# A change to a kernel

A Trainium2 kernel in raw Bass. Each change is traced through the code before it is run; then its result is given, and at the end why.

## The inputs

From the reference program:

~~~python
kernel_name = 'mk_macaron_d1_jaxref_r8_9f1245'
~~~

The reference program's inputs, by name, type and shape:

~~~text
L0_attn_hidden_states: float32 [16, 256, 128]
L0_attn_rel_pos: float32 [1]
L0_attn_Wq: float32 [128, 128]
L0_attn_Wk: float32 [128, 128]
L0_attn_Wv: float32 [128, 128]
L0_attn_Wo: float32 [128, 128]
L0_ffn_router_w: float32 [128, 8]
L0_ffn_router_b: float32 [8]
L0_ffn_W1: float32 [8, 128, 512]
L0_ffn_b1: float32 [8, 512]
L0_ffn_W2: float32 [8, 512, 128]
L0_ffn_b2: float32 [8, 128]
~~~

## The kernel

This version passes the check below. Parts that the changes do not touch are left out, as marked.

~~~python
from contextlib import ExitStack
import concourse.bass as bass
from concourse import mybir
FP32 = mybir.dt.float32
FP32R = mybir.dt.float32r
BF16 = mybir.dt.bfloat16
I32 = mybir.dt.int32
U32 = mybir.dt.uint32
ALU = mybir.AluOpType
ACT = mybir.ActivationFunctionType
AXX = mybir.AxisListType.X
SEQS, SEQ_LEN, D = 16, 256, 128
EXPERTS, FF = 8, 512
HEADS = 8
HEAD_DIM = D // HEADS
EPS = 1e-5
TILE = 128
ROWS = SEQS * SEQ_LEN
ROW_TILES = ROWS // TILE
PAIR = SEQ_LEN // TILE
PAIRS = ROW_TILES // PAIR
TOP_K = 2
PICKS = TOP_K * ROW_TILES
# ... lines 24 to 29 stand in the diff
                      ("before", TILE), ("column", TILE), ("tile_base", PICKS),
                      ("head_rows", HEADS), ("low_first", EXPERTS), ("partition", 1)):
# ... lines 32 to 35 left out
    def __init__(self, c, turn=None, unroll=1):
        self.c, self.turn, self.unroll = c, turn, unroll
# ... lines 38 to 40 left out
    def after(self, k):
        return Step(self.c + k, self.turn, self.unroll)
    def within(self, count):
        return self.turn is not None or 0 <= self.c < count
    def slot(self, ring):
        return self.c % ring
    def round(self, ring):
        return self.c // ring if self.turn is None else self.turn * (self.unroll // ring) + self.c // ring
def wait_step(eng, sem, step, per=1):
    if step.turn is None and step.c < 0:
        return
    eng.wait_ge(sem, (step.n + 1) * per)
def wait_slot(eng, sems, step, per=16):
    if step.turn is None and step.c < 0:
        return
    ring = len(sems)
    eng.wait_ge(sems[step.slot(ring)], (step.round(ring) + 1) * per)
def run_steps(eng, count, unroll, lag, lead, body, group=None, tail=0):
# ... lines 59 to 70 left out
def build(nc, x_in, router_w, router_b, W1, b1, W2, b2, Wq, Wk, Wv, Wo, consts_in, score_decay_in, out):
    ctx = ExitStack()
    with ctx:
        def sb(name, shape, dt=FP32):
            return ctx.enter_context(nc.sbuf_tensor(name, shape, dt))
        def psum(name, width):
            return ctx.enter_context(nc.psum_tensor(name, [TILE, width], FP32))
        def sem(name):
            return ctx.enter_context(nc.semaphore(name))
        def sems(names, suffix):
            return {n: sem(f"{n}_{suffix}") for n in names.split()}
# ... lines 82 to 87 stand in the diff
        const = {n: consts[:, a:b] for n, (a, b) in CONST_COLUMNS.items()}
        score_decay = sb("score_decay", [TILE, HEADS * TILE])
        w_q = sb("w_q", [D, D])
        w_kv = sb("w_kv", [D, 2 * D])
        w_o = sb("w_o", [D, D])
        w_router = sb("w_router", [D, TILE])
        bias_router = sb("bias_router", [TILE, EXPERTS])
        w1_high = sb("w1_high", [D, EXPERTS * FF], FP32R)
        w1_low = sb("w1_low", [D, EXPERTS * FF], FP32R)
        w1_raw = sb("w1_raw", [D, EXPERTS * FF])
        w2 = sb("w2", [TILE, EXPERTS * FF_CHUNKS * D])
        bias1 = sb("bias1", [TILE, EXPERTS * FF])
        bias2 = sb("bias2", [TILE, EXPERTS * FF])
        before_bf = sb("before_bf", [TILE, TILE], BF16)
# ... lines 102 to 114 stand in the diff
        def per_expert(name, dt=FP32):
            return sb(name, [TILE, ROW_TILES, EXPERTS], dt)
# ... lines 117 to 128 left out
        ends = sb("ends", [TILE, EXPERTS + 1])
        shift = sb("shift", [TILE, EXPERTS])
        place = per_expert("place")
# ... lines 132 to 152 stand in the diff
        hidden = sb("hidden", [TILE, 2, FF])
# ... lines 154 to 160 stand in the diff
        k_first = sb("k_first", [TILE, 2, D])
        V_STEP = TILE + HEAD_DIM
        v_blocks = sb("v_blocks", [TILE, 2, PAIR, HEADS * V_STEP])
        state = sb("state", [D, 2, D])
        weights = sb("weights", [TILE, PAIR, HEADS * TILE])
# ... lines 166 to 169 left out
        bank4, bank5, bank6, bank7 = (psum(f"bank{i}", 512) for i in range(4, 8))
        ps_scores = [bank01, bank23]
        ps_got_t = [bank01[:, 0:TILE], bank01[:, 512:512 + TILE]]
# ... lines 173 to 194 stand in the diff
        WEIGHTS_READY = [att["weights_ready0"], att["weights_ready1"]]
        def x_pair(step):
            return x[:, bass.ds(step.n * (PAIR * D), PAIR * D)]
# ... lines 198 to 206 stand in the diff
              .then_inc(weights_loaded, 16)
# ... lines 208 to 213 stand in the diff
                             .rearrange("(t p) d -> p t d", p=TILE),
                             norm[:, which, b.slot(2), :].rearrange("p (t d) -> p t d", d=D))\
                  .then_inc(rows_stored[f][b.slot(2)], 16)
            def store_result(f, j):
# ... lines 218 to 303 stand in the diff
                act.wait_ge(route[f]["gap_ready"], 1)
                nc.scalar.activation(gap_exp[:, :], gap[:, :], ACT.Exp).then_inc(route[f]["exp_ready"], 1)
            def split_high(f, j):
                wait_step(act, expert[f]["got_t_ps"], j)
                wait_step(act, expert[f]["hidden_ps"], j.after(-2))
                nc.scalar.activation(got_high[:, j.slot(2), :], ps_got_t[j.slot(2)], ACT.Copy)\
                  .then_inc(expert[f]["high_ready"], 1)
# ... lines 311 to 320 left out
            def copy_queries(b):
                u = b.slot(2)
# ... lines 323 to 331 stand in the diff
                wait_step(act, att["o_ps"], b)
                wait_step(act, att["proj_ps"], b.after(-1))
                nc.scalar.activation(o_t[:, :], bank7[:, 0:SEQ_LEN], ACT.Copy).then_inc(att["o_ready"], 1)
            def middle(s):
                if s.after(1).within(PAIRS):
# ... lines 337 to 368 stand in the diff
                nc.vector.memset(wait_carrier[:, :], 0.0)
            def take_stats(s, b, which):
# ... lines 371 to 374 left out
                last.then_inc(s["stats_done"], 1)
                wait_step(dve, s["stats_done"], b)
                carry_wait()
                for t in range(PAIR):
# ... lines 379 to 400 stand in the diff
                    logits[:, bass.ds(b.n * PAIR, PAIR), :],
                    ps.rearrange("p (t c) -> p t c", t=PAIR)[:, :, 0:EXPERTS],
# ... lines 403 to 412 stand in the diff
            def route_rows(f):
                r = route[f]
                done = [0]
                def link(ins):
                    done[0] += 1
                    ins.then_inc(r["chain"], 1)
                    dve.wait_ge(r["chain"], done[0])
# ... lines 420 to 463 left out
                    link(nc.vector.tensor_reduce(place_f[:, k, :], ranked[:, :, :], AXX, ALU.add))
                link(nc.vector.tensor_copy(place_i[:, :], place_f[:, :, :].rearrange("p k t -> p (k t)")))
# ... lines 466 to 505 stand in the diff
                    expert_offset[0:1, bass.ds(first.n, count)], engines=[mybir.EngineType.DVE], min_val=0,
# ... lines 507 to 540 left out
            def run_experts(f):
                offsets.clear()
# ... lines 543 to 550 stand in the diff
                    for t in range(PAIR):
                        row = x[:, bass.ds((b.n * PAIR + t) * D, D)]
                        nc.vector.scalar_tensor_tensor(row, back[:, u, k, t, :],
# ... lines 554 to 575 stand in the diff
                  .then_inc(att["state_ready"], 1)
            def add_projection(b):
                wait_step(dve, att["proj_ps"], b)
                nc.vector.tensor_tensor(x_pair(b), x_pair(b), bank7[:, SEQ_LEN:2 * SEQ_LEN], ALU.add)\
# ... lines 580 to 622 stand in the diff
            def transpose_norm(s, b, which, ps):
                wait_step(pe, s["norm_ready"], b)
                for t in range(PAIR):
                    last = nc.tensor.transpose(ps[:, t * TILE:(t + 1) * TILE],
                                               norm[:, which, b.slot(2), t * D:(t + 1) * D], identity)
                last.then_inc(s["norm_t_ps"], 1)
            def router(s, b, ps):
                wait_step(pe, s["norm_t_ready"], b)
                for t in range(PAIR):
                    last = nc.tensor.matmul(ps[:, t * TILE:(t + 1) * TILE],
                                            norm_t[:, 1, b.slot(2), t * TILE:(t + 1) * TILE], w_router[:, :],
                                            start=True, stop=True)
                last.then_inc(s["logits_ps"], 1)
# ... lines 636 to 702 left out
            def expert_step(f, s):
# ... lines 704 to 708 left out
                    second_product(f, s)
# ... lines 710 to 716 stand in the diff
            def project(b):
                u = b.slot(2)
                wait_step(pe, att["norm_t_ready"], b)
                wait_step(pe, att["state_ready"], b.after(-1))
# ... lines 721 to 726 left out
            def make_state(b):
                u = b.slot(2)
                wait_step(pe, att["kv_ready"], b)
                nc.tensor.matmul(bank5[:, 3 * D:4 * D], k_first[:, u, :], v_diagonal(u, 0), start=True, stop=True)\
                  .then_inc(att["state_ps"], 1)
            def score(b, c):
# ... lines 733 to 740 left out
                last.then_inc(SCORES_PS[c], 1)
            def mix_values(b):
                u = b.slot(2)
                wait_step(pe, att["x_ready"], b.after(-1))
                for c in range(PAIR):
# ... lines 746 to 751 stand in the diff
                        last = nc.tensor.matmul(bank7[:, c * TILE:(c + 1) * TILE],
# ... lines 753 to 755 left out
                last.then_inc(att["o_ps"], 1)
            def project_out(b):
                wait_step(pe, att["o_ready"], b)
                for c in range(PAIR):
                    last = nc.tensor.matmul(bank7[:, SEQ_LEN + c * D:SEQ_LEN + (c + 1) * D],
# ... lines 761 to 789 stand in the diff
    import numpy as np
# ... lines 791 to 793 left out
    scale = float(HEAD_DIM) ** -0.5
    parts = {
        "identity": np.eye(TILE),
        "same_head": head[:, None] == head[None, :],
        "query_decay": scale * gamma[head][:, None] ** (i[None, :] + 1),
# ... lines 799 to 808 stand in the diff
        table[:, a:b] = parts[name]
# ... lines 810 to 812 left out
def kernel(L0_attn_hidden_states, L0_attn_rel_pos, L0_attn_Wq, L0_attn_Wk, L0_attn_Wv, L0_attn_Wo,
# ... lines 814 to 826 left out
    ins = [nc.dram_tensor(n, a.shape, mybir.dt.from_np(a.dtype), kind="ExternalInput").ap()
# ... lines 828 to 831 left out
~~~

## The check

Each version is built for the chip and then run in the instruction-level simulator with its race detector on. The run must end, and the outputs must be finite and agree with the reference within bounds. A version can fail by a data race, a semaphore race, a deadlock, NaN or inf, wrong values, a read of memory that it has not written, or a refusal by the build. The simulator fills memory that was never written with NaN and refuses most reads of bytes that still belong to an earlier tile.

## Change 1, to the kernel above

~~~diff
--- before.py
+++ after.py
@@ -24,6 +24,8 @@
 FF_CHUNKS = FF // TILE
 SLOT_TILES = PICKS + EXPERTS
 FAR_BELOW = -3.0e38
+AHEAD = 7
+NOWHERE = float(1 << 20)
 CONST_COLUMNS = {}
 _at = 0
 for _name, _width in (("identity", TILE), ("same_head", D), ("query_decay", TILE), ("key_decay", D),
@@ -82,6 +84,7 @@
         def ring(name, count):
             return [sem(f"{name}_{i}") for i in range(count)]
         norm_rows = nc.dram_tensor("norm_rows", (ROWS, D), FP32, kind="Internal").ap()
+        pick_rows = nc.dram_tensor("pick_rows", (TOP_K * ROWS, D), FP32, kind="Internal").ap()
         slot_rows = nc.dram_tensor("slot_rows", (SLOT_TILES * TILE, D), FP32, kind="Internal").ap()
         x = sb("x_rows", [TILE, ROW_TILES * D])
         consts = sb("consts", [TILE, CONST_WIDTH])
@@ -102,13 +105,14 @@
         ones_bf = sb("ones_bf", [TILE, TILE], BF16)
         ones_row = sb("ones_row", [TILE, EXPERTS * ROW_TILES])
         column_bf = sb("column_bf", [TILE, TILE], BF16)
-        tile_base_bf = sb("tile_base_bf", [TILE, PICKS], BF16)
         wait_carrier = sb("wait_carrier", [TILE, 1])
         stats = sb("stats", [TILE, 2, 2, PAIR, 6])
         moments = sb("moments", [TILE, 2, 2, PAIR, 2])
         var_eps = sb("var_eps", [TILE, 2, 2, PAIR])
-        deviation = sb("deviation", [TILE, 2, 2, PAIR])
+        inv_var = sb("inv_var", [TILE, 2, 2, PAIR])
+        neg_mean = sb("neg_mean", [TILE, 2, 2, PAIR])
         inv_dev = sb("inv_dev", [TILE, 2, 2, PAIR])
+        offset_dev = sb("offset_dev", [TILE, 2, 2, PAIR])
         norm = sb("norm", [TILE, 2, 2, PAIR * D])
         norm_t = sb("norm_t", [D, 2, 2, PAIR * TILE])
         logits = sb("logits", [TILE, ROW_TILES, EXPERTS])
@@ -132,21 +136,23 @@
         place_f = sb("place_f", [TILE, TOP_K, ROW_TILES])
         place_i = sb("place_i", [TILE, PICKS], I32)
         place_part_i = sb("place_part_i", [TILE, 2, PICKS], I32)
-        place_part_bf = sb("place_part_bf", [TILE, 2, PICKS], BF16)
+        place_part = sb("place_part", [TILE, 2, PICKS])
         gap = sb("gap", [TILE, ROW_TILES])
         gap_exp = sb("gap_exp", [TILE, ROW_TILES])
         gap_sum = sb("gap_sum", [TILE, ROW_TILES])
         gate = sb("gate", [TILE, TOP_K, ROW_TILES])
         low_hot = sb("low_hot", [TILE, 2, 4, TILE], BF16)
-        high_hot = sb("high_hot", [TILE, 2, 4, SLOT_TILES], BF16)
         high_value = sb("high_value", [TILE, 2, 4, 2 * SLOT_TILES], BF16)
         slot_row_f = sb("slot_row_f", [TILE, SLOT_TILES])
-        slot_row = sb("slot_row", [TILE, SLOT_TILES], U32)
+        slot_row_sum = sb("slot_row_sum", [TILE, SLOT_TILES])
+        slot_row_i = sb("slot_row_i", [TILE, SLOT_TILES], I32)
+        spare = sb("spare", [TILE, SLOT_TILES])
+        slot_table = sb("slot_table", [TILE, SLOT_TILES + AHEAD, 2], U32)
         past_end = sb("past_end", [TILE, SLOT_TILES, EXPERTS - 1])
         tile_start = sb("tile_start", [TILE, SLOT_TILES])
         tile_expert_f = sb("tile_expert_f", [TILE, SLOT_TILES])
         expert_offset = sb("expert_offset", [TILE, SLOT_TILES], I32)
-        row_index = sb("row_index", [TILE, 4], U32)
+        row_index = sb("row_index", [TILE, 4 * 2], U32)
         got = sb("got", [TILE, 4, D])
         got_high = sb("got_high", [D, 2, TILE], FP32R)
         got_low = sb("got_low", [D, 2, TILE], FP32R)
@@ -154,7 +160,7 @@
         hidden_t = sb("hidden_t", [TILE, 2, FF])
         result = sb("result", [TILE, 4, D])
         back_index = sb("back_index", [TILE, 2 * PAIR * TOP_K], U32)
-        back = sb("back", [TILE, 2, TOP_K, PAIR, D])
+        back = sb("back", [TILE, 4, TOP_K, PAIR, D])
         q_blocks = w1_raw[:, :].rearrange("p (u h i) -> p u h i", u=2, h=HEADS)
         k_t = sb("k_t", [D, 2, SEQ_LEN])
         q_later = sb("q_later", [D, 2, TILE])
@@ -173,22 +179,24 @@
         ps_hidden = [bank23[:, 0:512], bank23[:, 512:1024]]
         ps_hidden_t = [bank4, bank5]
         ps_result = [bank6[:, 0:D], bank7[:, 0:D]]
-        consts_loaded, weights_loaded, x_loaded = sem("consts_loaded"), sem("weights_loaded"), sem("x_loaded")
-        consts_ready, w1_split, zeroed = sem("consts_ready"), sem("w1_split"), sem("zeroed")
+        consts_loaded, router_loaded, weights_loaded = sem("consts_loaded"), sem("router_loaded"), sem("weights_loaded")
+        x_loaded, x_rest_loaded = sem("x_loaded"), sem("x_rest_loaded")
+        consts_ready, w1_high_ready, w1_low_ready = sem("consts_ready"), sem("w1_high_ready"), sem("w1_low_ready")
+        router_zeroed, table_zeroed, v_zeroed = sem("router_zeroed"), sem("table_zeroed"), sem("v_zeroed")
         w1_loaded = sem("w1_loaded")
-        prep = [sems("stats_done moments_done var_ready dev_ready inv_ready norm_ready norm_t_ps norm_t_ready "
+        prep = [sems("stats_done moments_done var_ready inv_ready dev_ready offset_ready norm_ready norm_t_ps "
+                     "norm_t_ready "
                      "logits_ps logits_ready", f"prep{f}") for f in range(2)]
         rows_stored = [ring(f"rows_stored_prep{f}", 2) for f in range(2)]
-        route = [sems("chain picked ranks_ps gap_ready exp_ready hot_low hot_high hot_ready table_ps "
-                      "places_ready table_ready", f"route{f}") for f in range(2)]
+        route = [sems("chain picked ranks_ps gap_ready exp_ready hot_ready table_ps rows_ready experts_ready", f"route{f}") for f in range(2)]
         expert = [sems("index_copied got_t_ps high_ready low_ready hidden_ps hidden_ready hidden_t_ps "
                        "hidden_t_ready result_ps result_ready", f"ffn{f}") for f in range(2)]
         gathered = [ring(f"gathered_ffn{f}", 4) for f in range(2)]
         result_stored = [ring(f"result_stored_ffn{f}", 4) for f in range(2)]
-        back_gathered = [ring(f"back_gathered{f}", 2) for f in range(2)]
+        back_gathered, back_loaded = ring("back_gathered", 2), ring("back_loaded", 4)
         comb = [sems("index_copied first_added added", f"back{f}") for f in range(2)]
-        att = sems("stats_done moments_done var_ready dev_ready inv_ready norm_ready norm_t_ps norm_t_ready "
-                   "qkv_ps q_ready k_ready kv_ready state_ps state_ready scores_ps0 scores_ps1 weights_ready0 "
+        att = sems("stats_done moments_done var_ready inv_ready dev_ready offset_ready norm_ready norm_t_ps "
+                   "norm_t_ready qkv_ps k_ready kv_ready q_later_ready state_ps state_ready scores_ps0 scores_ps1 weights_ready0 "
                    "weights_ready1 o_ps o_ready proj_ps x_ready", "att")
         out_stored = ring("out_stored", 2)
         SCORES_PS = [att["scores_ps0"], att["scores_ps1"]]
@@ -198,9 +206,13 @@
         block = ctx.enter_context(nc.Block())
         @block.sync
         def _(sp):
-            sp.dma_start(consts[:, :], consts_in).then_inc(consts_loaded, 16)
-            sp.dma_start(x[:, :].rearrange("p (t d) -> p t d", d=D),
-                         x_in.rearrange("b (t p) d -> p (b t) d", p=TILE)).then_inc(x_loaded, 16)
+            def rows_of(a, b):
+                return x_in[a:b, :, :].rearrange("b (t p) d -> p (b t) d", p=TILE)
+            sp.dma_start(x[:, 0:4 * PAIR * D].rearrange("p (t d) -> p t d", d=D), rows_of(0, 4)).then_inc(x_loaded, 16)
+            sp.dma_start(x[:, 4 * PAIR * D:].rearrange("p (t d) -> p t d", d=D), rows_of(4, SEQS))\
+              .then_inc(x_rest_loaded, 16)
+            sp.dma_start(w1_raw[:, :].rearrange("p (e f) -> p e f", e=EXPERTS), W1.rearrange("e p f -> p e f"))\
+              .then_inc(w1_loaded, 16)
             sp.dma_start(w2[:, :].rearrange("p (e c d) -> p e c d", e=EXPERTS, c=FF_CHUNKS),
                          W2.rearrange("e (c p) d -> p e c d", p=TILE)).then_inc(weights_loaded, 16)
             sp.dma_start(bias1[:, :], b1.rearrange("e f -> (e f)").partition_broadcast(TILE))\
@@ -208,6 +220,9 @@
             sp.dma_start(bias2[:, :].rearrange("p (e f) -> p e f", e=EXPERTS)[:, :, 0:D],
                          b2.rearrange("e d -> (e d)").partition_broadcast(TILE)
                            .rearrange("p (e d) -> p e d", e=EXPERTS)).then_inc(weights_loaded, 16)
+            for w, source in ((w_q[:, :], Wq), (w_kv[:, 0:D], Wk), (w_kv[:, D:2 * D], Wv), (w_o[:, :], Wo),
+                              (score_decay[:, :], score_decay_in)):
+                sp.dma_start(w, source).then_inc(weights_loaded, 16)
             def store_norm(f, b, which):
                 wait_step(sp, prep[f]["norm_ready"], b)
                 sp.dma_start(norm_rows[bass.ds(b.n * (PAIR * TILE), PAIR * TILE), :]
@@ -218,86 +233,142 @@
                 wait_step(sp, expert[f]["result_ready"], j)
                 sp.dma_start(slot_rows[bass.ds(j.n * TILE, TILE), :], result[:, j.slot(4), :])\
                   .then_inc(result_stored[f][j.slot(4)], 16)
+            def load_back(b):
+                wait_step(sp, comb[1]["added"], b.after(-4), PAIR)
+                for k in range(TOP_K):
+                    sp.dma_start(back[:, b.slot(4), k, :, :],
+                                 pick_rows.rearrange("(k t p) d -> k p t d", k=TOP_K, p=TILE)
+                                 [k][:, bass.ds(b.n * PAIR, PAIR), :]).then_inc(back_loaded[b.slot(4)], 16)
             def store_out(b):
                 wait_step(sp, comb[1]["added"], b, PAIR)
                 sp.dma_start(out[bass.ds(b.n, 1), :, :].rearrange("b (t p) d -> p (b t) d", p=TILE),
                              x_pair(b).rearrange("p (t d) -> p t d", d=D)).then_inc(out_stored[b.slot(2)], 16)
-            for f in range(2):
-                run_steps(sp, PAIRS, 2, 0, 0, lambda b: store_norm(f, b, 1))
-                run_steps(sp, SLOT_TILES, 4, 0, 0, lambda j: store_result(f, j))
-            run_steps(sp, PAIRS, 2, 0, 0, store_out)
+            def last_step(b):
+                if b.after(3).within(PAIRS):
+                    load_back(b.after(3))
+                if b.within(PAIRS):
+                    store_out(b)
+            run_steps(sp, PAIRS, 2, 0, 0, lambda b: store_norm(0, b, 1))
+            run_steps(sp, SLOT_TILES, 4, 0, 0, lambda j: store_result(0, j))
+            run_steps(sp, PAIRS, 2, 0, 0, lambda b: store_norm(1, b, 1))
+            for s in range(4):
+                sp.wait_ge(result_stored[1][s], SLOT_TILES // 4 * 16)
+            run_steps(sp, PAIRS, 4, 0, 3, last_step)
             for s in range(2):
                 sp.wait_ge(out_stored[s], PAIRS // 2 * 16)
         @block.gpsimd
         def _(pool):
-            nc.gpsimd.memset(v_blocks[:, :, :, :].rearrange("p a b c -> p (a b c)"), 0.0).then_inc(zeroed, 1)
+            nc.gpsimd.memset(slot_table[:, :, :].rearrange("p j c -> p (j c)"), 0).then_inc(table_zeroed, 1)
+            nc.gpsimd.memset(v_blocks[:, :, :, :].rearrange("p a b c -> p (a b c)"), 0.0).then_inc(v_zeroed, 1)
+            pool.wait_ge(w1_high_ready, 1)
+            nc.gpsimd.tensor_tensor(w1_low[:, :], w1_raw[:, :], w1_high[:, :].bitcast(FP32), ALU.subtract)\
+              .then_inc(w1_low_ready, 1)
             def copy_row_index(f, j):
-                nc.gpsimd.tensor_copy(row_index[:, j.slot(4):j.slot(4) + 1], slot_row[:, bass.ds(j.n, 1)])\
+                nc.gpsimd.tensor_copy(row_index[:, j.slot(4) * 2:j.slot(4) * 2 + 2],
+                                      slot_table[:, bass.ds(j.n, 1), :].rearrange("p a c -> p (a c)"))\
                   .then_inc(expert[f]["index_copied"], 1)
             def gather_tile(f, j):
-                wait_step(pool, expert[f]["index_copied"], j)
-                wait_step(pool, expert[f]["got_t_ps"], j.after(-4))
-                if j.after(1).within(SLOT_TILES):
-                    wait_slot(pool, gathered[f], j.after(1 - 4))
-                    copy_row_index(f, j.after(1))
+                n = j.slot(4) * 2
                 nc.gpsimd.indirect_dma_start(
                     out=got[:, j.slot(4), :], out_offset=None, in_=norm_rows,
-                    in_offset=bass.IndirectOffsetOnAxis(ap=row_index[:, j.slot(4):j.slot(4) + 1], axis=0))\
+                    in_offset=bass.IndirectOffsetOnAxis(ap=row_index[:, n:n + 1], axis=0))\
                   .then_inc(gathered[f][j.slot(4)], 16)
-            def copy_back_index(f, b):
+            def gather_step(j):
+                wait_step(pool, expert[0]["index_copied"], j)
+                wait_step(pool, expert[0]["got_t_ps"], j.after(-4))
+                if j.after(1).within(SLOT_TILES):
+                    wait_slot(pool, gathered[0], j.after(1 - 4))
+                    copy_row_index(0, j.after(1))
+                gather_tile(0, j)
+            def gather_scatter_step(j):
+                done = j.after(-AHEAD)
+                wait_step(pool, expert[1]["index_copied"], j)
+                if j.within(SLOT_TILES):
+                    wait_step(pool, expert[1]["got_t_ps"], j.after(-4))
+                if done.within(SLOT_TILES):
+                    wait_step(pool, expert[1]["result_ready"], done)
+                if j.after(1).within(SLOT_TILES + AHEAD):
+                    if j.after(1 - 4).within(SLOT_TILES):
+                        wait_slot(pool, gathered[1], j.after(1 - 4))
+                    wait_slot(pool, result_stored[1], done.after(1 - 4))
+                    copy_row_index(1, j.after(1))
+                if j.within(SLOT_TILES):
+                    gather_tile(1, j)
+                if done.within(SLOT_TILES):
+                    n = j.slot(4) * 2 + 1
+                    nc.gpsimd.indirect_dma_start(
+                        out=pick_rows, out_offset=bass.IndirectOffsetOnAxis(ap=row_index[:, n:n + 1], axis=0),
+                        in_=result[:, done.slot(4), :], in_offset=None, bounds_check=TOP_K * ROWS - 1,
+                        oob_is_err=False).then_inc(result_stored[1][done.slot(4)], 16)
+            def copy_back_index(b):
                 u = b.slot(2)
                 nc.gpsimd.tensor_copy(
                     back_index[:, u * 4:u * 4 + 4].rearrange("p (k t) -> p k t", k=TOP_K),
                     place_i[:, :].bitcast(U32).rearrange("p (k t) -> p k t", k=TOP_K)
-                    [:, :, bass.ds(b.n * PAIR, PAIR)]).then_inc(comb[f]["index_copied"], 1)
-            def gather_back(f, b):
+                    [:, :, bass.ds(b.n * PAIR, PAIR)]).then_inc(comb[0]["index_copied"], 1)
+            def gather_back(b):
                 u = b.slot(2)
-                wait_step(pool, comb[f]["index_copied"], b)
-                wait_step(pool, comb[f]["added"], b.after(-2), PAIR)
+                wait_step(pool, comb[0]["index_copied"], b)
+                wait_step(pool, comb[0]["added"], b.after(-2), PAIR)
                 if b.after(1).within(PAIRS):
-                    wait_slot(pool, back_gathered[f], b.after(1 - 2), 16 * 4)
-                    copy_back_index(f, b.after(1))
+                    wait_slot(pool, back_gathered, b.after(1 - 2), 16 * 4)
+                    copy_back_index(b.after(1))
                 for k in range(TOP_K):
                     for t in range(PAIR):
                         n = u * 4 + k * PAIR + t
                         nc.gpsimd.indirect_dma_start(
                             out=back[:, u, k, t, :], out_offset=None, in_=slot_rows,
                             in_offset=bass.IndirectOffsetOnAxis(ap=back_index[:, n:n + 1], axis=0))\
-                          .then_inc(back_gathered[f][u], 16)
-            for f in range(2):
-                pool.wait_ge(route[f]["table_ready"], 1)
+                          .then_inc(back_gathered[u], 16)
+            def table_and_rows(f):
+                pool.wait_ge(route[f]["rows_ready"], 1)
                 for s in range(2):
                     pool.wait_ge(rows_stored[f][s], PAIRS // 2 * 16)
-                copy_row_index(f, Step(0))
-                run_steps(pool, SLOT_TILES, 4, 0, 1, lambda j: gather_tile(f, j) if j.within(SLOT_TILES) else None)
-                for s in range(4):
-                    pool.wait_ge(result_stored[f][s], SLOT_TILES // 4 * 16)
-                copy_back_index(f, Step(0))
-                run_steps(pool, PAIRS, 2, 0, 1, lambda b: gather_back(f, b) if b.within(PAIRS) else None)
+            table_and_rows(0)
+            copy_row_index(0, Step(0))
+            run_steps(pool, SLOT_TILES, 4, 0, 0, gather_step, tail=1)
+            for s in range(4):
+                pool.wait_ge(result_stored[0][s], SLOT_TILES // 4 * 16)
+            copy_back_index(Step(0))
+            run_steps(pool, PAIRS, 2, 0, 0, gather_back, tail=1)
+            table_and_rows(1)
+            copy_row_index(1, Step(0))
+            run_steps(pool, SLOT_TILES, 4, 8, 0, lambda j: gather_scatter_step(j)
+                      if j.within(SLOT_TILES + AHEAD) else None)
         @block.scalar
         def _(act):
-            act.dma_start(w_q[:, :], Wq).then_inc(weights_loaded, 16)
-            act.dma_start(w_kv[:, 0:D], Wk).then_inc(weights_loaded, 16)
-            act.dma_start(w_kv[:, D:2 * D], Wv).then_inc(weights_loaded, 16)
-            act.dma_start(w_o[:, :], Wo).then_inc(weights_loaded, 16)
-            act.dma_start(score_decay[:, :], score_decay_in).then_inc(weights_loaded, 16)
-            act.wait_ge(zeroed, 2)
-            act.dma_start(w_router[:, 0:EXPERTS], router_w).then_inc(consts_loaded, 16)
-            act.dma_start(bias_router[:, :], router_b.partition_broadcast(TILE)).then_inc(consts_loaded, 16)
-            act.dma_start(w1_raw[:, :].rearrange("p (e f) -> p e f", e=EXPERTS),
-                          W1.rearrange("e p f -> p e f")).then_inc(w1_loaded, 16)
-            def sqrt_pair(s, b, which):
-                wait_step(act, s["var_ready"], b)
-                nc.scalar.activation(deviation[:, which, b.slot(2), :], var_eps[:, which, b.slot(2), :],
-                                     ACT.Sqrt).then_inc(s["dev_ready"], 1)
+            act.dma_start(consts[:, :], consts_in).then_inc(consts_loaded, 16)
+            act.wait_ge(router_zeroed, 1)
+            act.dma_start(w_router[:, 0:EXPERTS], router_w).then_inc(router_loaded, 16)
+            act.dma_start(bias_router[:, :], router_b.partition_broadcast(TILE)).then_inc(router_loaded, 16)
+            def normalise(s, b, which, reader, stored=None):
+                u = b.slot(2)
+                wait_step(act, s["inv_ready"], b)
+                nc.scalar.activation(inv_dev[:, which, u, :], inv_var[:, which, u, :], ACT.Sqrt)\
+                  .then_inc(s["dev_ready"], 1)
+                wait_step(act, s["dev_ready"], b)
+                for t in range(PAIR):
+                    last = nc.scalar.activation(offset_dev[:, which, u, t:t + 1], neg_mean[:, which, u, t:t + 1],
+                                                ACT.Copy, scale=inv_dev[:, which, u, t:t + 1])
+                last.then_inc(s["offset_ready"], 1)
+                wait_step(act, s["offset_ready"], b)
+                wait_step(act, reader, b.after(-2))
+                if stored is not None:
+                    wait_slot(act, stored, b.after(-2))
+                for t in range(PAIR):
+                    last = nc.scalar.activation(norm[:, which, u, t * D:(t + 1) * D],
+                                                x[:, bass.ds((b.n * PAIR + t) * D, D)], ACT.Identity,
+                                                bias=offset_dev[:, which, u, t:t + 1],
+                                                scale=inv_dev[:, which, u, t:t + 1])
+                last.then_inc(s["norm_ready"], 1)
             def copy_norm_t(s, b, which, ps, readers):
                 wait_step(act, s["norm_t_ps"], b)
                 wait_step(act, readers, b.after(-2))
                 nc.scalar.activation(norm_t[:, which, b.slot(2), :], ps, ACT.Copy)\
                   .then_inc(s["norm_t_ready"], 1)
             def first_prep(b):
-                if b.after(2).within(PAIRS):
-                    sqrt_pair(prep[0], b.after(2), 1)
+                if b.after(1).within(PAIRS):
+                    normalise(prep[0], b.after(1), 1, prep[0]["norm_t_ps"], rows_stored[0])
                 if b.within(PAIRS):
                     copy_norm_t(prep[0], b, 1, (bank6, bank7)[b.slot(2)][:, 0:SEQ_LEN], prep[0]["logits_ps"])
             def exp_gap(f):
@@ -323,9 +394,8 @@
                 wait_step(act, att["qkv_ps"], b)
                 wait_step(act, SCORES_PS[1], b.after(-2))
                 for h in range(HEADS):
-                    last = nc.scalar.activation(q_blocks[:, u, h, :], bank4[:, 0:SEQ_LEN], ACT.Copy,
-                                                scale=const["head_rows"][:, h:h + 1])
-                last.then_inc(att["q_ready"], 1)
+                    nc.scalar.activation(q_blocks[:, u, h, :], bank4[:, 0:SEQ_LEN], ACT.Copy,
+                                         scale=const["head_rows"][:, h:h + 1])
                 nc.scalar.activation(k_t[:, u, :], bank4[:, SEQ_LEN:2 * SEQ_LEN], ACT.Copy)\
                   .then_inc(att["k_ready"], 1)
             def copy_o(b):
@@ -337,32 +407,32 @@
                     copy_norm_t(att, s.after(1), 0, bank6[:, 0:SEQ_LEN], att["qkv_ps"])
                     copy_queries(s.after(1))
                 if s.after(2).within(PAIRS):
-                    sqrt_pair(att, s.after(2), 0)
+                    normalise(att, s.after(2), 0, att["norm_t_ps"])
                 if s.within(PAIRS):
                     copy_o(s)
-                    sqrt_pair(prep[1], s, 1)
+                if s.after(-2).within(PAIRS):
+                    copy_norm_t(prep[1], s.after(-2), 1, bank6[:, SEQ_LEN:2 * SEQ_LEN], prep[1]["logits_ps"])
                 if s.after(-1).within(PAIRS):
-                    copy_norm_t(prep[1], s.after(-1), 1, bank6[:, SEQ_LEN:2 * SEQ_LEN], prep[1]["logits_ps"])
-            act.wait_ge(consts_loaded, 48)
-            run_steps(act, PAIRS, 2, 0, 2, first_prep)
+                    normalise(prep[1], s.after(-1), 1, prep[1]["norm_t_ps"], rows_stored[1])
+            run_steps(act, PAIRS, 2, 0, 1, first_prep)
             act.wait_ge(w1_loaded, 16)
-            nc.scalar.activation(w1_high[:, :], w1_raw[:, :], ACT.Copy).then_inc(w1_split, 1)
+            nc.scalar.activation(w1_high[:, :], w1_raw[:, :], ACT.Copy).then_inc(w1_high_ready, 1)
             exp_gap(0)
             run_steps(act, SLOT_TILES, 4, 0, 4, lambda s: expert_step(0, s))
-            run_steps(act, PAIRS, 2, 1, 2, middle)
+            act.wait_ge(w1_low_ready, 1)
+            run_steps(act, PAIRS, 2, 2, 2, middle)
             exp_gap(1)
             run_steps(act, SLOT_TILES, 4, 0, 4, lambda s: expert_step(1, s))
         @block.vector
         def _(dve):
-            nc.vector.memset(w_router[:, :], 0.0).then_inc(zeroed, 1)
+            nc.vector.memset(w_router[:, :], 0.0).then_inc(router_zeroed, 1)
             nc.vector.memset(ones_bf[:, :], 1.0)
             nc.vector.memset(ones_row[:, :], 1.0)
             nc.vector.memset(total[:, 0:1], 0.0)
             nc.vector.memset(ends[:, 0:1], 0.0)
-            dve.wait_ge(consts_loaded, 48)
+            dve.wait_ge(consts_loaded, 16)
             nc.vector.tensor_copy(before_bf[:, :], const["before"])
             nc.vector.tensor_copy(column_bf[:, :], const["column"])
-            nc.vector.tensor_copy(tile_base_bf[:, :], const["tile_base"])
             nc.vector.tensor_scalar(tile_start[:, :], const["column"][:, 0:SLOT_TILES], float(TILE), None, ALU.mult)\
               .then_inc(consts_ready, 1)
             def carry_wait():
@@ -379,22 +449,12 @@
                     last = nc.vector.bn_aggr(moments[:, which, u, t, :], stats[:, which, u, t, :])
                 last.then_inc(s["moments_done"], 1)
                 wait_step(dve, s["moments_done"], b)
+                nc.vector.tensor_scalar(neg_mean[:, which, u, :], moments[:, which, u, :, 0], -1.0, None, ALU.mult)
                 nc.vector.tensor_scalar(var_eps[:, which, u, :], moments[:, which, u, :, 1], EPS, None, ALU.add)\
                   .then_inc(s["var_ready"], 1)
-            def normalise(s, b, which, reader, stored=None):
-                u = b.slot(2)
-                wait_step(dve, s["dev_ready"], b)
-                nc.vector.reciprocal(inv_dev[:, which, u, :], deviation[:, which, u, :]).then_inc(s["inv_ready"], 1)
-                wait_step(dve, s["inv_ready"], b)
-                wait_step(dve, reader, b.after(-2))
-                if stored is not None:
-                    wait_slot(dve, stored, b.after(-2))
-                for t in range(PAIR):
-                    last = nc.vector.tensor_scalar(norm[:, which, u, t * D:(t + 1) * D],
-                                                   x[:, bass.ds((b.n * PAIR + t) * D, D)],
-                                                   moments[:, which, u, t, 0:1], inv_dev[:, which, u, t:t + 1],
-                                                   ALU.subtract, ALU.mult)
-                last.then_inc(s["norm_ready"], 1)
+                wait_step(dve, s["var_ready"], b)
+                wait_step(dve, s["norm_ready"], b.after(-2))
+                nc.vector.reciprocal(inv_var[:, which, u, :], var_eps[:, which, u, :]).then_inc(s["inv_ready"], 1)
             def add_router_bias(s, b, ps):
                 wait_step(dve, s["logits_ps"], b)
                 nc.vector.tensor_tensor(
@@ -403,10 +463,10 @@
                     bias_router[:, :].unsqueeze(1).to_broadcast([TILE, PAIR, EXPERTS]), ALU.add)\
                   .then_inc(s["logits_ready"], 1)
             def first_prep(b):
+                if b.turn is None and b.c + 2 == 4:
+                    dve.wait_ge(x_rest_loaded, 16)
                 if b.after(2).within(PAIRS):
                     take_stats(prep[0], b.after(2), 1)
-                if b.after(1).within(PAIRS):
-                    normalise(prep[0], b.after(1), 1, prep[0]["norm_t_ps"], rows_stored[0])
                 if b.after(-1).within(PAIRS):
                     add_router_bias(prep[0], b.after(-1),
                                     (bank6, bank7)[b.after(-1).slot(2)][:, SEQ_LEN:2 * SEQ_LEN])
@@ -466,40 +526,45 @@
                 nc.vector.tensor_scalar(place_part_i[:, 0, :], place_i[:, :], TILE - 1, None, ALU.bitwise_and)
                 link(nc.vector.tensor_scalar(place_part_i[:, 1, :], place_i[:, :], TILE.bit_length() - 1, None,
                                              ALU.logical_shift_right))
-                link(nc.vector.tensor_copy(place_part_bf[:, :, :], place_part_i[:, :, :]))
+                link(nc.vector.tensor_copy(place_part[:, :, :], place_part_i[:, :, :]))
                 def hot_group(g):
                     u = g.slot(2)
                     wait_step(dve, r["table_ps"], g.after(-2))
-                    nc.vector.tensor_tensor(
-                        low_hot[:, u, :, :], column_bf[:, :].unsqueeze(1).to_broadcast([TILE, 4, TILE]),
-                        place_part_bf[:, 0, bass.ds(g.n * 4, 4)].unsqueeze(2).to_broadcast([TILE, 4, TILE]),
-                        ALU.is_equal)
-                    nc.vector.tensor_tensor(
-                        high_hot[:, u, :, :],
-                        column_bf[:, 0:SLOT_TILES].unsqueeze(1).to_broadcast([TILE, 4, SLOT_TILES]),
-                        place_part_bf[:, 1, bass.ds(g.n * 4, 4)].unsqueeze(2).to_broadcast([TILE, 4, SLOT_TILES]),
-                        ALU.is_equal).then_inc(r["hot_high"], 1)
-                    wait_step(dve, r["hot_high"], g)
-                    nc.vector.tensor_tensor(
-                        high_value[:, u, :, 0:SLOT_TILES], high_hot[:, u, :, :],
-                        tile_base_bf[:, bass.ds(g.n * 4, 4)].unsqueeze(2).to_broadcast([TILE, 4, SLOT_TILES]),
-                        ALU.mult)
-                    nc.vector.tensor_scalar(high_value[:, u, :, SLOT_TILES:2 * SLOT_TILES], high_hot[:, u, :, :],
-                                            const["partition"], None, ALU.mult).then_inc(r["hot_ready"], 1)
+                    for i in range(4):
+                        column = bass.ds(g.n * 4 + i, 1)
+                        nc.vector.tensor_scalar(low_hot[:, u, i, :], column_bf[:, :], place_part[:, 0, column], None,
+                                                ALU.is_equal)
+                        nc.vector.tensor_scalar(high_value[:, u, i, 0:SLOT_TILES], column_bf[:, 0:SLOT_TILES],
+                                                place_part[:, 1, column], const["tile_base"][:, column],
+                                                ALU.is_equal, ALU.mult)
+                        last = nc.vector.tensor_scalar(high_value[:, u, i, SLOT_TILES:2 * SLOT_TILES],
+                                                       column_bf[:, 0:SLOT_TILES], place_part[:, 1, column],
+                                                       const["partition"], ALU.is_equal, ALU.mult)
+                    last.then_inc(r["hot_ready"], 1)
                 run_steps(dve, PICKS // 4, 2, 0, 0, hot_group)
+                dve.wait_ge(table_zeroed, 1)
+                dve.wait_ge(r["table_ps"], PICKS // 4)
+                link(nc.vector.tensor_copy(slot_row_f[:, :], bank5[:, 0:SLOT_TILES]))
+                link(nc.vector.tensor_tensor(slot_row_sum[:, :], slot_row_f[:, :],
+                                             bank5[:, SLOT_TILES:2 * SLOT_TILES], ALU.add))
+                link(nc.vector.tensor_scalar(slot_row_i[:, :], slot_row_sum[:, :], -1.0, 0.0, ALU.add, ALU.max))
+                if f == 1:
+                    link(nc.vector.tensor_scalar(spare[:, :], slot_row_sum[:, :], 0.0, NOWHERE, ALU.is_equal,
+                                                 ALU.mult))
+                    nc.vector.scalar_tensor_tensor(slot_table[:, AHEAD:, 1], slot_row_sum[:, :], -1.0, spare[:, :],
+                                                   ALU.add, ALU.add)
+                nc.vector.tensor_scalar(slot_table[:, 0:SLOT_TILES, 0].bitcast(I32), slot_row_i[:, :], ROWS - 1, None,
+                                        ALU.bitwise_and).then_inc(r["rows_ready"], 1)
+                link(nc.vector.tensor_tensor(
+                    past_end[:, :, :], tile_start[:, :].unsqueeze(2).to_broadcast([TILE, SLOT_TILES, EXPERTS - 1]),
+                    ends[:, 1:EXPERTS].unsqueeze(1).to_broadcast([TILE, SLOT_TILES, EXPERTS - 1]), ALU.is_ge))
+                link(nc.vector.tensor_reduce(tile_expert_f[:, :], past_end[:, :, :], AXX, ALU.add))
+                nc.vector.tensor_scalar(expert_offset[:, :], tile_expert_f[:, :], float(FF), None, ALU.mult)\
+                  .then_inc(r["experts_ready"], 1)
                 dve.wait_ge(r["exp_ready"], 1)
                 link(nc.vector.tensor_scalar(gap_sum[:, :], gap_exp[:, :], 2.0, 2.0, ALU.mult, ALU.add))
                 link(nc.vector.reciprocal(gate[:, 0, :], gap_sum[:, :]))
                 link(nc.vector.tensor_tensor(gate[:, 1, :], gate[:, 0, :], gap_exp[:, :], ALU.mult))
-                link(nc.vector.tensor_tensor(
-                    past_end[:, :, :], tile_start[:, :].unsqueeze(2).to_broadcast([TILE, SLOT_TILES, EXPERTS - 1]),
-                    ends[:, 1:EXPERTS].unsqueeze(1).to_broadcast([TILE, SLOT_TILES, EXPERTS - 1]), ALU.is_ge))
-                link(nc.vector.tensor_reduce(tile_expert_f[:, :], past_end[:, :, :], AXX, ALU.add))
-                link(nc.vector.tensor_scalar(expert_offset[:, :], tile_expert_f[:, :], float(FF), None, ALU.mult))
-                dve.wait_ge(r["table_ps"], PICKS // 4)
-                link(nc.vector.tensor_copy(slot_row_f[:, :], bank5[:, 0:SLOT_TILES]))
-                nc.vector.tensor_tensor(slot_row[:, :], slot_row_f[:, :], bank5[:, SLOT_TILES:2 * SLOT_TILES],
-                                        ALU.add).then_inc(r["table_ready"], 1)
             offsets = {}
             def load_offsets(first, count):
                 _, values = nc.values_load_multi_w_load_instructions(
@@ -543,8 +608,11 @@
                 run_steps(dve, SLOT_TILES, 4, 0, 4, lambda s: expert_step(f, s),
                           group=lambda first: load_offsets(first, 6))
             def add_back(f, b):
-                u = b.slot(2)
-                wait_slot(dve, back_gathered[f], b, 16 * 4)
+                u = b.slot(2) if f == 0 else b.slot(4)
+                if f == 0:
+                    wait_slot(dve, back_gathered, b, 16 * 4)
+                else:
+                    wait_slot(dve, back_loaded, b, 16 * TOP_K)
                 for k in range(TOP_K):
                     if k:
                         wait_step(dve, comb[f]["first_added"], b, PAIR)
@@ -554,22 +622,24 @@
                                                        gate[:, k, bass.ds(b.n * PAIR + t, 1)], row,
                                                        ALU.mult, ALU.add)\
                           .then_inc(comb[f]["added" if k else "first_added"], 1)
-            def weigh_scores(b):
-                for c in range(PAIR):
-                    wait_step(dve, SCORES_PS[c], b)
-                    wait_step(dve, att["o_ps"], b.after(-1))
-                    nc.vector.tensor_tensor(weights[:, c, :], ps_scores[c][:, :], score_decay[:, :], ALU.mult)\
-                      .then_inc(WEIGHTS_READY[c], 1)
+            def weigh_scores(b, c):
+                wait_step(dve, SCORES_PS[c], b)
+                wait_step(dve, att["o_ps"], b.after(-1))
+                nc.vector.tensor_tensor(weights[:, c, :], ps_scores[c][:, :], score_decay[:, :], ALU.mult)\
+                  .then_inc(WEIGHTS_READY[c], 1)
             def copy_keys_values(b):
                 u = b.slot(2)
-                wait_step(dve, att["k_ready"], b)
+                wait_step(dve, att["qkv_ps"], b)
                 wait_step(dve, att["o_ps"], b.after(-2))
-                nc.vector.tensor_tensor(q_later[:, u, :], bank4[:, TILE:SEQ_LEN], const["query_decay"], ALU.mult)
                 nc.vector.tensor_tensor(k_first[:, u, :], bank5[:, 0:D], const["key_decay"], ALU.mult)
                 for c in range(PAIR):
                     last = nc.vector.tensor_copy(v_diagonal(u, c), bank5[:, D * (1 + c):D * (2 + c)]
                                                  .rearrange("p (h e) -> p h e", h=HEADS))
                 last.then_inc(att["kv_ready"], 1)
+            def decay_queries(b):
+                wait_step(dve, att["k_ready"], b)
+                nc.vector.tensor_tensor(q_later[:, b.slot(2), :], bank4[:, TILE:SEQ_LEN], const["query_decay"],
+                                        ALU.mult).then_inc(att["q_later_ready"], 1)
             def mask_state(b):
                 wait_step(dve, att["state_ps"], b)
                 nc.vector.tensor_tensor(state[:, b.slot(2), :], bank5[:, 3 * D:4 * D], const["same_head"], ALU.mult)\
@@ -580,43 +650,37 @@
                   .then_inc(att["x_ready"], 1)
             def middle(s):
                 if s.within(PAIRS):
-                    weigh_scores(s)
-                if s.after(-2).within(PAIRS):
-                    add_router_bias(prep[1], s.after(-2), bank6[:, SEQ_LEN:2 * SEQ_LEN])
-                if s.after(1).within(PAIRS):
-                    copy_keys_values(s.after(1))
-                if s.after(1).within(PAIRS):
-                    mask_state(s.after(1))
+                    weigh_scores(s, 1)
                 if s.after(2).within(PAIRS):
                     add_back(0, s.after(2))
                     wait_step(dve, comb[0]["added"], s.after(2), PAIR)
                     take_stats(att, s.after(2), 0)
+                if s.after(1).within(PAIRS):
+                    copy_keys_values(s.after(1))
+                    decay_queries(s.after(1))
+                    mask_state(s.after(1))
+                    weigh_scores(s.after(1), 0)
                 if s.within(PAIRS):
                     add_projection(s)
+                if s.after(-2).within(PAIRS):
+                    add_router_bias(prep[1], s.after(-2), bank6[:, SEQ_LEN:2 * SEQ_LEN])
+                if s.within(PAIRS):
                     wait_step(dve, att["x_ready"], s)
                     take_stats(prep[1], s, 1)
-                if s.after(2).within(PAIRS):
-                    normalise(att, s.after(2), 0, att["norm_t_ps"])
-                if s.within(PAIRS):
-                    normalise(prep[1], s, 1, prep[1]["norm_t_ps"], rows_stored[1])
-            dve.wait_ge(consts_ready, 1)
             dve.wait_ge(x_loaded, 16)
             run_steps(dve, PAIRS, 2, 1, 2, first_prep)
             dve.wait_ge(prep[0]["logits_ready"], PAIRS)
-            dve.wait_ge(w1_split, 1)
-            nc.vector.tensor_tensor(w1_low[:, :], w1_raw[:, :], w1_high[:, :].bitcast(FP32), ALU.subtract)\
-              .then_inc(w1_split, 1)
             route_rows(0)
-            dve.wait_ge(route[0]["table_ready"], 1)
+            dve.wait_ge(route[0]["experts_ready"], 1)
             dve.wait_ge(weights_loaded, 16 * 8)
-            dve.wait_ge(zeroed, 2)
+            dve.wait_ge(v_zeroed, 1)
             run_experts(0)
             run_steps(dve, PAIRS, 2, 2, 2, middle)
             dve.wait_ge(prep[1]["logits_ready"], PAIRS)
             route_rows(1)
-            dve.wait_ge(route[1]["table_ready"], 1)
+            dve.wait_ge(route[1]["experts_ready"], 1)
             run_experts(1)
-            run_steps(dve, PAIRS, 2, 0, 0, lambda b: add_back(1, b))
+            run_steps(dve, PAIRS, 4, 0, 0, lambda b: add_back(1, b))
         @block.tensor
         def _(pe):
             identity = const["identity"]
@@ -710,7 +774,7 @@
                 if s.after(4).within(SLOT_TILES):
                     transpose_got(f, s.after(4))
             def run_experts(f):
-                pe.wait_ge(route[f]["table_ready"], 1)
+                pe.wait_ge(route[f]["experts_ready"], 1)
                 offsets.clear()
                 run_steps(pe, SLOT_TILES, 4, 0, 4, lambda s: expert_step(f, s),
                           group=lambda first: load_offsets(first, 6))
@@ -746,6 +810,7 @@
                     wait_step(pe, WEIGHTS_READY[c], b)
                     if c:
                         wait_step(pe, att["state_ready"], b)
+                        wait_step(pe, att["q_later_ready"], b)
                         nc.tensor.matmul(bank7[:, TILE:SEQ_LEN], state[:, u, :], q_later[:, u, :],
                                          start=True, stop=False)
                     for h in range(HEADS):
@@ -761,29 +826,34 @@
                                             o_t[:, c * TILE:(c + 1) * TILE], w_o[:, :], start=True, stop=True)
                 last.then_inc(att["proj_ps"], 1)
             def middle(s):
-                if s.within(PAIRS):
-                    for c in range(PAIR):
-                        score(s, c)
                 if s.after(1).within(PAIRS):
-                    wait_step(pe, prep[1]["logits_ready"], s.after(-2))
+                    wait_step(pe, prep[1]["logits_ready"], s.after(-3))
                     transpose_norm(att, s.after(1), 0, bank6[:, 0:SEQ_LEN])
                     project(s.after(1))
-                    make_state(s.after(1))
                 if s.within(PAIRS):
                     mix_values(s)
+                if s.after(1).within(PAIRS):
+                    make_state(s.after(1))
+                if s.after(-2).within(PAIRS):
+                    wait_step(pe, prep[1]["logits_ready"], s.after(-3))
+                    transpose_norm(prep[1], s.after(-2), 1, bank6[:, SEQ_LEN:2 * SEQ_LEN])
+                if s.after(1).within(PAIRS):
+                    score(s.after(1), 0)
+                if s.within(PAIRS):
                     project_out(s)
-                if s.after(-1).within(PAIRS):
-                    wait_step(pe, prep[1]["logits_ready"], s.after(-2))
-                    transpose_norm(prep[1], s.after(-1), 1, bank6[:, SEQ_LEN:2 * SEQ_LEN])
-                    router(prep[1], s.after(-1), bank6[:, SEQ_LEN:2 * SEQ_LEN])
+                if s.after(-2).within(PAIRS):
+                    router(prep[1], s.after(-2), bank6[:, SEQ_LEN:2 * SEQ_LEN])
+                if s.after(1).within(PAIRS):
+                    score(s.after(1), 1)
             pe.wait_ge(consts_ready, 1)
+            pe.wait_ge(router_loaded, 32)
             run_steps(pe, PAIRS, 2, 0, 1, first_prep)
             route_rows(0)
-            pe.wait_ge(w1_split, 2)
+            pe.wait_ge(w1_low_ready, 1)
             pe.wait_ge(weights_loaded, 16 * 8)
             run_experts(0)
-            pe.wait_ge(zeroed, 2)
-            run_steps(pe, PAIRS, 2, 1, 1, middle)
+            pe.wait_ge(v_zeroed, 1)
+            run_steps(pe, PAIRS, 2, 2, 1, middle)
             route_rows(1)
             run_experts(1)
 def shape_constants():
@@ -799,10 +869,10 @@
         "key_decay": gamma[head][None, :] ** (TILE - 1 - i[:, None]),
         "before": i[:, None] < i[None, :],
         "column": np.broadcast_to(i[None, :], (TILE, TILE)),
-        "tile_base": np.broadcast_to((np.arange(PICKS) % ROW_TILES * TILE)[None, :], (TILE, PICKS)),
+        "tile_base": np.broadcast_to((np.arange(PICKS) * TILE)[None, :], (TILE, PICKS)),
         "head_rows": head[:, None] == np.arange(HEADS)[None, :],
         "low_first": np.broadcast_to((EXPERTS - np.arange(EXPERTS))[None, :], (TILE, EXPERTS)),
-        "partition": i[:, None],
+        "partition": i[:, None] + 1,
     }
     table = np.zeros((TILE, CONST_WIDTH), np.float32)
     for name, (a, b) in CONST_COLUMNS.items():
~~~

### Trace

1. The diff, in order.
- Constants: `AHEAD = 7`, `NOWHERE`.
- Buffers: `pick_rows` in DRAM; `inv_var`, `neg_mean` and `offset_dev` replace `deviation`; `place_part` becomes FP32; `slot_table` replaces `slot_row`; `row_index` has two columns per slot; `back` has four slots.
- Semaphores: the load, zero and split names are divided; `offset_ready`, `q_later_ready`, `rows_ready`, `experts_ready` and `back_loaded` are new.
- sync: `x` is loaded in two parts, and `load_back` is new.
- gpsimd: computes `w1_low`, gathers both rounds, scatters results in round 1.
- scalar: `normalise` moves here from vector.
- vector: `take_stats` gains `neg_mean` and `inv_var`; the hot groups, table and `middle` are reordered.
- tensor: `middle` is reordered.
- Host table: `tile_base` and `partition` change values.

2. Table values. `tile_base` reaches 63*128 = 8064, exact in BF16 (63 needs six bits). `partition` is 1 to 128, also exact. An occupied slot sums to pick+1 and an empty one to 0. Column 0 is `max(sum-1,0) & 4095`, the token row. Column 1 is sum-1, or -1+1048576 = 1048575 for an empty slot, above `bounds_check` 8191. Both scalar pointers in the `tensor_scalar` for `high_value` are FP32, so they share a dtype as the Trainium skill's VectorE page requires. The values hold.

3. `slot_table` first reads and writes. gpsimd memsets it and increments `table_zeroed`; vector waits for that before writing. `copy_row_index` follows `rows_ready`. Column 1 is stored from index 7, and step j reads entry j for slot j-7. The last j is 78, giving slot 71; the table has 79 entries, so the bound is met.

4. `row_index` reuse in round 1. At step j the copy for j+1 overwrites the slot of j-3, which fed gather j-3 and scatter j-10. The waits are `gathered[1]` for j-3 and `result_stored[1]` for `done.after(1 - 4)` = j-10. At j=10, gather 7 and scatter 0 are both waited for. At j=77 the gather wait is skipped for 74, which does not exist, and scatter 67 is waited for. Reuse is closed.

5. Could the seven-step scatter delay deadlock with result slots of four? Result j's predecessor j-4 is scattered at gpsimd step j+3. That step needs `got_t_ps` for j-1 and `result_ready` for j-4. The tensor engine transposes `s.after(4)`, so `got_t_ps` j-1 belongs to its step j-5. Both are older than result j, so no cycle appears in the printed lines. The wait of the result writer is left out.

6. `w1_raw` and `q_blocks` are one memory. gpsimd reads `w1_raw` for `w1_low`; scalar writes `q_blocks` in `middle` only after `act.wait_ge(w1_low_ready, 1)`. That closes the alias.

7. `x` in two parts. Pairs 0 to 3 arrive under `x_loaded`. `take_stats` for pair 4 runs at vector step c=2, where `x_rest_loaded` is awaited only if `b.turn is None`. Is step 2 peeled by `run_steps(dve, PAIRS, 2, 1, 2, first_prep)`? The body of `run_steps` is left out. This stays open and carries little weight.

8. Statistics handover, vector side. For pair b, u = b%2:
- `nc.vector.tensor_scalar(neg_mean[:, which, u, :], moments..., -1.0, ...)`
- `tensor_scalar(var_eps...)` increments `var_ready`
- `wait_step(dve, s["var_ready"], b)`
- `wait_step(dve, s["norm_ready"], b.after(-2))`
- `reciprocal(inv_var...)` increments `inv_ready`.

Scalar waits for `inv_ready`, takes the square root, waits for `dev_ready`, then reads `neg_mean[:, which, u, t:t + 1]` into `offset_dev`. For the first read, `neg_mean` precedes the reciprocal on vector, which is strict FIFO, and the semaphore is on a later vector instruction after the `var_ready` wait. The read after write is fine.

9. Does anything hold the next write of the same `neg_mean` slot until scalar has read it? The wait for `norm_ready` of b-2 stands below the `neg_mean` write. It protects `inv_var` but comes too late for `neg_mean`. Other waits must be looked for.

10. First preparation by hand, `prep[0]`, which=1:
- Vector step -2: `take_stats(0)` writes `neg_mean[:,1,0]`; `inv_ready` = 1.
- Step -1: `take_stats(1)` writes slot 1; `norm_ready` wait for pair -1 returns at once; `inv_ready` = 2.
- Step 0: `take_stats(2)`, u=0. It awaits its own `stats_done` 3 and `moments_done` 3, then writes `neg_mean[:,1,0]`. Only afterwards does it wait for `norm_ready` >= 1.

`add_router_bias` of pair -1 is not within range. So before that write vector has waited on nothing from scalar for pair 0. `carry_wait` is a vector memset of `wait_carrier` and involves no scalar semaphore.

11. Scalar at that time: step -1 runs `normalise` of pair 0: wait `inv_ready` >= 1, Sqrt, wait `dev_ready`, then two Copy activations reading `neg_mean[:,1,0]`. Sqrt may also need an activation table load, about 2.7 µs per set switch in the Trainium skill's ScalarE page, so the read can lie well after the vector write for pair 2. Engines run independently and only semaphores order them. The Copy read of pair 0 and the write of pair 2 are unordered.

12. Could the hidden start of `take_stats` (four lines) contain the wait? Those lines lie before this hunk and are unchanged from a version in which `dev_ready` was scalar's signal and vector alone read `moments`. They must hold `u`, the loop over t and the `bn_stats` call assigned to `last`. A wait on scalar progress there is not indicated, and the placement of `norm_ready` after the new write shows none was provided before it.

13. A middle trip, vector step 5: `take_stats(7)` writes slot 1, read by scalar for pair 5. Earlier waits give `norm_ready` of pair 4 (from `take_stats(6)`) and `logits_ps` of pair 3. Pair 5 is not covered, so the gap recurs at each step of this loop.

14. In `middle`, `take_stats(att, s.after(2), 0)` comes after `weigh_scores(s, 1)`, which depends on the transposed norm of pair s. That orders the scalar read of pair s there. Vector waits this way cover `att`, but not `prep[0]`.

15. Round-1 return. sync waits for all four `result_stored[1]` at 18*16 before `load_back`; its slot reuse waits for `added` of b-4. `back_loaded` gets 32 per round, matching `16 * TOP_K`. Closed.

16. Weighing. The unpeeled-step question on `x_rest_loaded` cannot be settled. The write-after-read on `neg_mean` is on printed lines, occurs at pair 2 in the very first loop, and no semaphore orders it on any schedule. A race detector should report it before any value is compared. The forecast is a data race between vector's write of `neg_mean` and scalar's read.

Verdict before the run: it fails with a data race (chance of passing: 10 in 100).

### Result

The version failed with a data race.

~~~text
RaceCondition: Single-core race (core 0)
WRITE(neg_mean) without proper synchronization with prior op READ(neg_mean) which is Activation instruction #5, but this WRITE is only synchronized with Activation instructions through #0.
Prior Instruction I-923 : ACT Activation wait:S[dev_ready_prep0]>=1 out=[dt.float32@offset_dev_set+4:[[8, 128], [1, 1]]] in=[dt.float32@neg_mean_set+4:[[8, 128], [1, 1]], 0, dt.float32@inv_dev_set+4:[[8, 128], [1, 1]], 0] func=ActivationFunctionType.Copy 
Current Instruction I-1688 : DVE TensorScalarPtr wait:S[moments_done_prep0]>=3 out=[dt.float32@neg_mean_set+4:[[8, 128], [1, 2]]] in=[dt.float32@moments_set+8:[[16, 128], [2, 2]], -1] op0=AluOpType.mult reverse0=False op1=AluOpType.bypass reverse1=False apply_transpose=False is_tensor_scalar_addr=False is_scalar_tensor_tensor=False is_tensor_tensor_scan=False negate_second_output=False 
~~~

## Trying a fix

Steps 9 to 11 found this. DVE I-1688, carrying `moments_done_prep0` >= 3, is pair 2's `neg_mean` write; ACT I-923, carrying `dev_ready_prep0` >= 1, is pair 0's unfinished read, Activation #5 against #0 known. The `norm_ready` wait must precede that write.

~~~diff
--- before.py
+++ after.py
@@ -450,9 +450,9 @@
                 last.then_inc(s["moments_done"], 1)
                 wait_step(dve, s["moments_done"], b)
+                wait_step(dve, s["norm_ready"], b.after(-2))
                 nc.vector.tensor_scalar(neg_mean[:, which, u, :], moments[:, which, u, :, 0], -1.0, None, ALU.mult)
                 nc.vector.tensor_scalar(var_eps[:, which, u, :], moments[:, which, u, :, 1], EPS, None, ALU.add)\
                   .then_inc(s["var_ready"], 1)
                 wait_step(dve, s["var_ready"], b)
-                wait_step(dve, s["norm_ready"], b.after(-2))
                 nc.vector.reciprocal(inv_var[:, which, u, :], var_eps[:, which, u, :]).then_inc(s["inv_ready"], 1)
             def add_router_bias(s, b, ps):
~~~

`norm_ready` of pair b-2 follows scalar's `offset_ready` wait, so both `neg_mean` reads are finished before the slot is rewritten, in `prep` and `att` alike; `inv_var` stays covered because its write comes later. The wait moves only above vector work, so no new cycle or count arises. The remaining risk is a fault the race hid, such as the peeling behind `x_rest_loaded`, which rests on left-out lines. Chance of passing: 87 in 100.

The patched version passed the check.

The pass confirms that ordering the `neg_mean` write after `norm_ready` of pair b-2 removes the race, and that no second fault trips the check, the `x_rest_loaded` doubt included; the patched version was not run on a chip. The patch cures the fault. "The `norm_ready` wait must precede that write" is too strict: a wait for `offset_ready` of b-2 would cover both reads. Given up is some overlap: `var_eps`, which scalar never reads, now waits too.

## Why change 1 failed

The deciding rule is from the Trainium skill's architecture page: engines run in parallel and only semaphores order them. Before the change no wait on scalar was needed here: vector itself read the mean from `moments`, and its own `stats_done` wait in `take_stats` kept the slot's next write, two pairs on, behind that read. A chip is exposed too: if vector runs ahead, pair 0 is normalised with pair 2's mean (not run).

The trace in hindsight. The cause is the true one. Steps 9 and 10 decided it: the `norm_ready` wait protects `inv_var` but "comes too late for `neg_mean`", and nothing before it in the loop waits on scalar for pair 0.

Step 12 rested on the left-out lines of `take_stats`; the message bears it out. Steps 5 and 7 left doubts on unprinted lines: the result writer's wait, and whether the `x_rest_loaded` trip is peeled. The patched version keeps that code and passes the check, so neither trips the check. Step 14 did not go through `prep[1]`, where `add_router_bias` of pair s-2 comes before `take_stats` of pair s and so orders scalar's reads of that slot.

To carry over. When a stage of a double-buffered chain moves to another engine, check for every buffer that it reads, new ones included, that a wait above the next write of that slot, and not merely above a neighbouring write, orders it after the reader two steps back, directly or through another engine.
